# A change to a kernel

A Trainium2 kernel in raw Bass. Each change is traced through the code before it is run; then its result is given, and at the end why.

## The inputs

The reference program's inputs, by name, type and shape:

~~~text
L0_attn_x: float32 [16, 256, 128]
L0_attn_W_q: float32 [128, 1024]
L0_attn_W_k: float32 [128, 1024]
L0_attn_W_v: float32 [128, 1024]
L0_attn_W_o: float32 [1024, 128]
L0_ffn_router_w: float32 [128, 8]
L0_ffn_router_b: float32 [8]
L0_ffn_W1: float32 [8, 128, 64]
L0_ffn_b1: float32 [8, 64]
L0_ffn_W2: float32 [8, 64, 128]
L0_ffn_b2: float32 [8, 128]
L1_attn_W_qkv: float32 [128, 384]
L1_attn_b_qkv: float32 [384]
L1_attn_W_out: float32 [128, 128]
L1_attn_b_out: float32 [128]
L1_attn_rel_emb_k: float32 [129, 8]
L1_attn_rel_emb_v: float32 [129, 8]
L1_ffn_router_w: float32 [128, 8]
L1_ffn_w0_kernel: float32 [8, 128, 688]
L1_ffn_w1_kernel: float32 [8, 128, 688]
L1_ffn_wo_kernel: float32 [8, 688, 128]
~~~

## The kernel

This version passes the check below. Parts that the changes do not touch are left out, as marked.

~~~python
import concourse.bass as bass
from concourse import mybir
from contextlib import ExitStack
F32 = mybir.dt.float32
BF16 = mybir.dt.bfloat16
U32 = mybir.dt.uint32
I32 = mybir.dt.int32
ALU = mybir.AluOpType
ACT = mybir.ActivationFunctionType
AX = mybir.AxisListType
P = 128
B, T, D = 16, 256, 128
NT = B * T // P
TPG = 4
NG = NT // TPG
# ... lines 16 to 19 left out
E = 8
# ... lines 21 to 23 left out
class Pool:
# ... lines 25 to 31 left out
    def sb(self, name, shape, dt=F32):
        return self.ctx.enter_context(self.nc.sbuf_tensor(name, shape, dt))
    def ps(self, name, shape=(P, 512), dt=F32):
        return self.ctx.enter_context(self.nc.psum_tensor(name, list(shape), dt))
    def sem(self, name):
        return self.ctx.enter_context(self.nc.semaphore(name))
class Steps:
    def __init__(self, sem, base=0):
        self.sem, self.base, self.n = sem, base, 0
    def value(self):
        self.n += 1
        return self.base + self.n
def up(n):
    return max(n, 0) if isinstance(n, int) else n
# ... lines 46 to 49 left out
def constants(nc, ident, mask, iota_e, ltri, ones_bf, group_base, one, load, loaded):
    with Pool(nc) as m:
# ... lines 52 to 54 left out
        with nc.Block() as block:
# ... lines 56 to 60 left out
            def _(pool):
# ... lines 62 to 66 left out
                nc.gpsimd.iota(io[:, :], pattern=[[1, E]], base=0, channel_multiplier=0).then_inc(cs, 1)
                nc.gpsimd.iota(io_g[:, :], pattern=[[CAP, NG], [0, TPG]], base=0, channel_multiplier=0).then_inc(cs, 1)
                pool.wait_ge(cs, 7)
                nc.gpsimd.tensor_copy(group_base[:, :], io_g[:, :]).then_inc(cs, 1)
                nc.gpsimd.affine_select(out=ident[:, :], in_=ident[:, :], compare_op=ALU.not_equal, fill=1.0,
                                        base=0, pattern=[[-1, P]], channel_multiplier=1).then_inc(cs, 1)
                nc.gpsimd.affine_select(out=mask[:, 0:T], in_=mask[:, 0:T], compare_op=ALU.is_ge, fill=0.0,
                                        base=0, pattern=[[1, T]], channel_multiplier=-1).then_inc(cs, 1)
                nc.gpsimd.affine_select(out=mask[:, T:T + P], in_=mask[:, T:T + P], compare_op=ALU.is_ge, fill=0.0,
                                        base=0, pattern=[[1, P]], channel_multiplier=-1).then_inc(cs, 1)
                nc.gpsimd.affine_select(out=ltri[:, :], in_=ltri[:, :], compare_op=ALU.is_gt, fill=0.0,
                                        base=0, pattern=[[1, P]], channel_multiplier=-1).then_inc(cs, 1)
                nc.gpsimd.tensor_copy(iota_e[:, :], io[:, :]).then_inc(cs, 1)
                pool.wait_ge(cs, 13)
def norm_stage(nc, x_all, xn_all, xnT_all, ident, router, logits, tag, loaded=None, loads=0):
    with Pool(nc) as m:
# ... lines 83 to 88 left out
        ps_t = [m.ps(f"{tag}ps_t{i}") for i in range(2)]
        ps_l = [m.ps(f"{tag}ps_l{i}", (P, TPG, E)) for i in range(2)]
# ... lines 91 to 100 left out
        with nc.Block() as block:
            @block.vector
            def _(v):
# ... lines 104 to 115 left out
                done(nc.vector.tensor_tensor(rstd[:, :], mean[:, :], mean[:, :], ALU.mult))
                done(nc.vector.tensor_scalar(rstd[:, :], rstd[:, :], 0.25, EPS, ALU.mult, ALU.add))
                done(nc.vector.tensor_tensor(mean[:, :], stats[:, :, 2], stats[:, :, 5], ALU.add))
                done(nc.vector.tensor_scalar(mean[:, :], mean[:, :], 1.0 / D, None, ALU.mult))
                nc.vector.tensor_tensor(rstd[:, :], rstd[:, :], mean[:, :], ALU.add).then_inc(var_ready, 1)
                done(nc.vector.tensor_tensor(mean2[:, :], stats[:, :, 1], stats[:, :, 4], ALU.add))
                done(nc.vector.tensor_scalar(mean2[:, :], mean2[:, :], 0.5, None, ALU.mult))
                v.wait_ge(std_ready, 1)
                done(nc.vector.reciprocal(rstd[:, :], rstd[:, :]))
                def group(half):
                    g = half * 2
                    for i in range(2):
# ... lines 128 to 130 left out
                        for j in range(TPG):
                            t = (g + i) * TPG + j
                            ins = nc.vector.tensor_scalar(xn[i][:, j, :], x_all[:, bass.ds(t, 1), :],
                                                          mean2[:, bass.ds(t, 1)], rstd[:, bass.ds(t, 1)],
                                                          ALU.subtract, ALU.mult)
# ... lines 136 to 142 left out
            def _(a):
                a.wait_ge(var_ready, 1)
                nc.scalar.activation(rstd[:, :], rstd[:, :], ACT.Sqrt).then_inc(std_ready, 1)
                def group(half):
                    g = half * 2
# ... lines 148 to 154 left out
            def _(pe):
                if loaded is not None:
                    pe.wait_ge(loaded, 16 * loads)
                def group(half):
                    g = half * 2
# ... lines 160 to 173 left out
            def _(pool):
                def group(half):
                    g = half * 2
# ... lines 177 to 187 left out
def bc(ap, axis, n):
    shape = list(ap.shape)
    shape.insert(axis, n)
    return ap.unsqueeze(axis).to_broadcast(shape)
def top2_steps(nc, v, done, soft, iota_e, m, tag, exp_start, exp_done):
    shape = [P, NT, E]
    mx = m.sb(tag + "mx", [P, NT])
    done(nc.vector.reduce_max(mx[:, :], soft[:, :, :], AX.X))
    nc.vector.tensor_tensor(soft[:, :, :], soft[:, :, :], bc(mx[:, :], 2, E), ALU.subtract).then_inc(exp_start, 1)
    v.wait_ge(exp_done, 1)
    done(nc.vector.reduce_sum(mx[:, :], soft[:, :, :], AX.X))
    done(nc.vector.reciprocal(mx[:, :], mx[:, :]))
    done(nc.vector.tensor_tensor(soft[:, :, :], soft[:, :, :], bc(mx[:, :], 2, E), ALU.mult))
    picks = []
    rest = soft
    for k in range(2):
# ... lines 204 to 207 left out
        done(nc.vector.reduce_max(gate[:, :], rest[:, :, :], AX.X))
        done(nc.vector.tensor_tensor(hot[:, :, :], rest[:, :, :], bc(gate[:, :], 2, E), ALU.is_equal))
        done(nc.vector.tensor_scalar(cand[:, :, :], hot[:, :, :], -16.0, None, ALU.mult))
        done(nc.vector.tensor_tensor(cand[:, :, :], cand[:, :, :], bc(iota_e[:, :], 1, NT), ALU.add))
        done(nc.vector.tensor_reduce(idx[:, :], cand[:, :, :], AX.X, ALU.min))
        done(nc.vector.tensor_tensor(hot[:, :, :], cand[:, :, :], bc(idx[:, :], 2, E), ALU.is_equal))
        done(nc.vector.tensor_scalar(idx[:, :], idx[:, :], 16.0, None, ALU.add))
        picks.append((hot, idx, gate))
        if k == 0:
            rest = m.sb(tag + "rest", shape)
            done(nc.vector.tensor_tensor(cand[:, :, :], soft[:, :, :], hot[:, :, :], ALU.mult))
            done(nc.vector.tensor_tensor(rest[:, :, :], soft[:, :, :], cand[:, :, :], ALU.subtract))
    return picks
def ffn0_stage(nc, x_all, xnT_all, logits, router_b, W1, b1, W2, b2, ident, iota_e, attn_load, attn_loaded):
    with Pool(nc) as m:
# ... lines 223 to 233 left out
        ps_h = [m.ps(f"f0ps_h{i}") for i in range(FC0)]
        ps_w = [m.ps(f"f0ps_w{i}") for i in range(2)]
        ps_t = m.ps("f0ps_t")
        ps_y = m.ps("f0ps_y", (P, TPG, D))
# ... lines 238 to 251 left out
        with nc.Block() as block:
# ... lines 253 to 263 left out
            def _(v):
# ... lines 265 to 269 left out
                done(nc.vector.tensor_tensor(wt[:, :, :], logits[:, :, :], bc(rb[:, :], 1, NT), ALU.add))
# ... lines 271 to 273 left out
                done(nc.vector.tensor_tensor(g1[:, :], g1[:, :], den[:, :], ALU.mult))
                done(nc.vector.tensor_tensor(g2[:, :], g2[:, :], den[:, :], ALU.mult))
                done(nc.vector.tensor_tensor(hot1[:, :, :], hot1[:, :, :], bc(g1[:, :], 2, E), ALU.mult))
                done(nc.vector.tensor_tensor(hot2[:, :, :], hot2[:, :, :], bc(g2[:, :], 2, E), ALU.mult))
                nc.vector.tensor_tensor(wt[:, :, :], hot1[:, :, :], hot2[:, :, :], ALU.add).then_inc(wt_ready, 1)
                def group(g):
                    for c in range(FC0):
                        v.wait_ge(h_ready, g * FC0 + c + 1)
                        v.wait_ge(w_done, g * FC0 + c + 1)
                        nc.vector.tensor_tensor(hw[:, c, :], h[:, c, :], ps_w[c % 2][:, :], ALU.mult).then_inc(hw_ready, 1)
# ... lines 284 to 289 left out
            def _(a):
# ... lines 291 to 294 left out
                def group(g):
                    a.wait_ge(w_done, g * FC0)
                    nc.scalar.activation(wx[:, :, :, :], bc(wt[:, bass.ds(g * TPG, TPG), :], 3, FF0 // E), ACT.Copy).then_inc(wx_ready, 1)
# ... lines 298 to 305 left out
            def _(pe):
# ... lines 307 to 312 left out
                def group(g, last=False):
# ... lines 314 to 317 left out
                    for c in range(FC0):
                        if c >= 2:
                            pe.wait_ge(hw_ready, up(g * FC0 + c - 1))
# ... lines 321 to 338 left out
def attn0_stage(nc, x_all, xnT_all, w_in, w_out, loaded, mask, one, zeros, clear):
    HB = T + P
    with Pool(nc) as m:
# ... lines 342 to 349 left out
        ps_qk = m.ps("a0ps_qk", (P, 2, T))
        ps_v = m.ps("a0ps_v", (P, 2, P))
        ps_A = [m.ps(f"a0ps_A{i}") for i in range(2)]
        ps_M = [m.ps(f"a0ps_M{i}") for i in range(2)]
        ps_o = m.ps("a0ps_o")
        ps_y = m.ps("a0ps_y", (P, 2, D))
# ... lines 356 to 365 left out
        with nc.Block() as block:
# ... lines 367 to 372 left out
            def _(pool):
                def copy(dst, src):
                    return nc.gpsimd.tensor_tensor(dst, src, one[:, :].to_broadcast([P, P]) if len(dst.shape) == 2
                                                   else bc(one[:, :].to_broadcast([P, P]), 1, 2), ALU.mult)
# ... lines 377 to 388 left out
            def _(pe):
# ... lines 390 to 395 left out
                def scores(b, p):
                    pe.wait_ge(qk_ready, b * PAIRS + p + 1)
                    for h in range(2):
                        r = slice(h * DK, (h + 1) * DK)
# ... lines 400 to 415 left out
                def outputs(b, p):
                    pe.wait_ge(o_ready, b * PAIRS + p + 1)
                    pe.wait_ge(v_ready, b * PAIRS + p + 1)
                    rows = [slice(h * DK, (h + 1) * DK) for h in range(2)]
                    for h, r in enumerate(rows):
                        pe.wait_ge(M_ready, (b * PAIRS + p) * 2 + h + 1)
                        nc.tensor.matmul(ps_o[r, 0:T], vv[:, 0, r], MT[h][:, 0:T], start=True, stop=False)
                    for h, r in enumerate(rows):
# ... lines 424 to 479 left out
            def _(v):
                nc.vector.memset(zeros[:, :, :], 0.0).then_inc(zero_ready, 1)
                def batch(b):
                    with v.Fori(0, PAIRS) as p:
                        for h in range(2):
                            v.wait_ge(A_done, (b * PAIRS + p) * 2 + h + 1)
                            nc.vector.tensor_tensor(AT[h][:, :], ps_A[h][:, 0:HB], mask[:, :], ALU.mult).then_inc(A_ready, 1)
                        for h in range(2):
                            v.wait_ge(M_done, (b * PAIRS + p) * 2 + h + 1)
                            nc.vector.tensor_tensor(MT[h][:, :], ps_M[h][:, 0:HB], mask[:, :], ALU.mult).then_inc(M_ready, 1)
# ... lines 490 to 514 left out
def gate1_stage(nc, logits, iota_e, ltri, ones_bf, gates, slot_ids, send_ids, group_base):
    with Pool(nc) as m:
# ... lines 517 to 525 left out
        ps_p = [m.ps(f"g1ps_p{k}", (P, TPG, NG, E)) for k in range(2)]
# ... lines 527 to 531 left out
        with nc.Block() as block:
            @block.vector
            def _(v):
# ... lines 535 to 542 left out
                for k in range(2):
                    hot, idx, gate = picks[k]
                    v.wait_ge(place_done, k + 1)
                    done(nc.vector.tensor_copy(place[:, :, :].rearrange("p (g q) e -> p q g e", q=TPG), ps_p[k][:, :, :, :]))
                    done(nc.vector.tensor_scalar(kept[:, :, :], place[:, :, :], float(CAP), None, ALU.is_lt))
                    done(nc.vector.tensor_tensor(kept[:, :, :], kept[:, :, :], hot[:, :, :], ALU.mult))
                    if k == 0:
                        nc.vector.tensor_copy(keptb[:, :, :], kept[:, :, :]).then_inc(kept_ready, 1)
                    done(nc.vector.tensor_tensor(place[:, :, :], place[:, :, :], kept[:, :, :], ALU.mult))
                    done(nc.vector.reduce_sum(pos[:, :], place[:, :, :], AX.X))
                    done(nc.vector.reduce_sum(flat[:, :], kept[:, :, :], AX.X))
                    done(nc.vector.tensor_scalar(slot[:, :], idx[:, :], float(ET), None, ALU.mult))
                    done(nc.vector.tensor_tensor(slot[:, :], slot[:, :], pos[:, :], ALU.add))
                    done(nc.vector.tensor_tensor(slot[:, :], slot[:, :], group_base[:, :], ALU.add))
                    done(nc.vector.tensor_tensor(gates[:, k, :], gate[:, :], flat[:, :], ALU.mult))
                    done(nc.vector.tensor_tensor(pos[:, :], slot[:, :], flat[:, :], ALU.mult))
                    done(nc.vector.tensor_copy(slot_ids[:, k, :], pos[:, :]))
                    done(nc.vector.tensor_scalar(gone[:, :], flat[:, :], -DROPPED, DROPPED, ALU.mult, ALU.add))
# ... lines 561 to 568 left out
            def _(pe):
                def tiles(t, q):
                    return t[:, :, :].rearrange("p (g q) e -> p q g e", q=TPG)[:, q, :, :]
                for k in range(2):
# ... lines 573 to 575 left out
                    for q in range(TPG):
# ... lines 577 to 579 left out
                        for n, (w, src, r) in enumerate(terms):
                            ins = nc.tensor.matmul(ps_p[k][:, q, :, :], w[:, :], tiles(src, r),
                                                   start=(n == 0), stop=(n == len(terms) - 1))
                    ins.then_inc(place_done, 1)
def ffn1_stage(nc, w0_d, w1_d, wo_d, slots_dram, eo_dram, xn_all, send_ids, ident, x_all, b_out):
# ... lines 585 to 587 left out
    with Pool(nc) as m:
# ... lines 589 to 596 left out
        ps_t = [m.ps(f"f1ps_t{i}") for i in range(2)]
        ps_a = [m.ps(f"f1ps_a{i}") for i in range(2)]
        ps_b = [m.ps(f"f1ps_b{i}") for i in range(2)]
        ps_o = [m.ps(f"f1ps_o{i}", (P, GH, D)) for i in range(2)]
# ... lines 601 to 612 left out
        with nc.Block() as block:
            @block.sync
            def _(sp):
                def experts(half, r):
                    for i in range(2):
                        e = r * 2 + i
                        g = slice(half * GH, (half + 1) * GH)
                        sp.wait_ge(o_done, up(half * E + e - 1))
# ... lines 621 to 629 left out
            def _(pool):
                def experts(half, r):
                    for i in range(2):
                        e = r * 2 + i
                        pool.wait_ge(o_ready, half * E + e + 1)
                        pool.dma_start(eo_v[bass.ds(e, 1), :, half * GH:(half + 1) * GH, :], eo[i][:, :, :]).then_inc(stored[i], 16)
                scatter(nc, slots_dram, xn_all, send_ids, range(NT // 2, NT), sent)
                nc.gpsimd.tensor_tensor(x_all[:, :, :], x_all[:, :, :], bc(b_out[:, :], 1, NT), ALU.add).then_inc(biased, 1)
                pool.wait_ge(sent, 16 * NT)
                for half in range(2):
                    rolled(pool, E // 2, lambda r: experts(half, r))
# ... lines 641 to 644 left out
            def _(pe):
                def transposes(R, i):
                    pe.wait_ge(loaded[i], (R + 1) * (16 * NL))
                    pe.wait_ge(xT_ready, up(R * 2 + i - 1))
# ... lines 649 to 651 left out
                def step(R, i, last=False):
                    q = R * 2 + i
                    pe.wait_ge(xT_ready, q + 1)
                    for u in range(HC):
                        n = hrows(u)
                        pe.wait_ge(a_ready, up(q * HC + u - 1))
                        pe.wait_ge(hid_ready, up(q * HC + u - 1))
# ... lines 659 to 663 left out
                    pe.wait_ge(o_ready, up(q - 1))
# ... lines 665 to 678 left out
            def _(a):
# ... lines 680 to 682 left out
                def step(R, i, last=False):
                    q = R * 2 + i
                    for u in range(HC):
                        n = hrows(u)
                        a.wait_ge(a_done, q * HC + u + 1)
                        a.wait_ge(hid_ready, up(q * HC + u - 1))
# ... lines 689 to 702 left out
            def _(v):
                def pair(R):
                    for i in range(2):
                        q = R * 2 + i
                        for u in range(HC):
                            n = hrows(u)
                            v.wait_ge(a_ready, q * HC + u + 1)
                            v.wait_ge(b_done, q * HC + u + 1)
                            nc.vector.tensor_tensor(hid[0:n, u, :], ge[0:n, u % 2, :], ps_b[u % 2][0:n, :], ALU.mult).then_inc(hid_ready, 1)
                rolled(v, PAIRS1, pair)
def scatter(nc, slots_dram, xn_all, send_ids, tiles, sent):
    for t in tiles:
        for k in range(2):
            nc.gpsimd.indirect_dma_start(
                out=slots_dram, out_offset=bass.IndirectOffsetOnAxis(ap=send_ids[:, k, t:t + 1], axis=0),
                in_=xn_all[:, t, :], in_offset=None, bounds_check=SLOTS - 1, oob_is_err=False).then_inc(sent, 16)
H1 = 16
HP = H1 // 2
QUARTERS = 4
PQ = HP // QUARTERS
HD = D // H1
REL = 64
NREL = 2 * REL + 1
# ... lines 726 to 731 stand in the diff
QW = QUAD * HD
TAB = 2 * T - 1
STACK = 16 * PARTS * (1 + PARTS)
class Attn1Front:
    def __init__(self, m):
        self.w_in = m.sb("a1w_in", [P, 3, D])
        self.w_out = m.sb("a1w_out", [P, D])
        self.qkf = m.sb("a1qkf", [P, 2, T])
        self.low = m.sb("a1low", [P, 2, T])
        self.prt = m.sb("a1prt", [P, PARTS, 2, T], BF16)
        self.stk = [m.sb(f"a1stk{i}", [KS, 2, H1, T], BF16) for i in range(2)]
        names = ("loaded xb_ready qk_done qk_ready split parts_out stacked0 stacked1 v_done v_ready R_done R_ready "
                 "S_done S_ready P_ready T_done Ta_ready Tv_ready X_done X_ready c_done cT_ready rrep_ready "
                 "rdT_done rdT_ready y_done y_added pool_step vec_step cleared ids_ready rows_in first_added combined").split()
        names += [f"skew_out{q}" for q in range(QUARTERS)]
        names += [f"skew_in{q}" for q in range(QUARTERS)]
        self.sm = {n: m.sem("a1" + n) for n in names}
        self.stacked = [self.sm["stacked0"], self.sm["stacked1"]]
def multiply_qk(nc, front, ps_p, xnT_all, n):
    for w in range(2):
        ins = nc.tensor.matmul(ps_p[:, w, :], front.w_in[:, w, :], xnT_all[:, bass.ds(n * T, T)], start=True, stop=True)
    ins.then_inc(front.sm["qk_done"], 1)
def keep_qk(nc, act, front, ps_p, bias_q, bias_k, n):
# ... lines 755 to 757 left out
    nc.scalar.activation(qkf[:, 0, :], ps_p[:, 0, :], ACT.Identity, bias=bias_q[:, 0:1], scale=float(HD) ** -0.5)
    nc.scalar.activation(qkf[:, 1, :], ps_p[:, 1, :], ACT.Identity, bias=bias_k[:, 0:1]).then_inc(front.sm["qk_ready"], 1)
def split_qk(ops, eng, front, one, n, free, count):
    sm, prt, low = front.sm, front.prt, front.low
# ... lines 762 to 764 left out
    for k in range(PARTS):
        ins = ops.tensor_tensor(prt[:, k, :, :], src[:, :, :], bc(one[:, :].to_broadcast([P, T]), 1, 2), ALU.mult)
# ... lines 767 to 777 left out
def stack(sp, front, parts, n, par, cs=range(PARTS)):
    sp.wait_ge(front.sm["parts_out"], (n + 1) * 16)
    stk = front.stk
    k_rows = parts.rearrange("(h d) k w t -> (d k) w h t", d=HD)
    q_rows = parts.rearrange("(h d) k w t -> d k w h t", d=HD)
    for c in cs:
        rows = slice(c * PARTS * HD, (c + 1) * PARTS * HD)
        sp.dma_start(stk[par][rows, 1, :, :], k_rows[:, 1, :, :]).then_inc(front.stacked[par], 16)
        for k in range(PARTS):
            sp.dma_start(stk[par][c * PARTS * HD + k:(c + 1) * PARTS * HD:PARTS, 0, :, :],
                         q_rows[:, (k + c) % PARTS, 0, :, :]).then_inc(front.stacked[par], 16)
class TableInputs:
    LOADS = 1 + 3 + 2 + 2 + 1
    def __init__(self, m):
        self.rk = m.sb("t1rk", [HD, NREL])
        self.rv = m.sb("t1rv", [1, TAB, HD])
        self.edge_v = m.sb("t1edge_v", [P, 2, HD])
# ... lines 795 to 798 left out
def load_table_inputs(sp, tin, rel_k, rel_v, b_qkv, b_out):
# ... lines 800 to 804 left out
    load(rv[:, 0:lo, :], rel_v[0:1, :].unsqueeze(1).to_broadcast([1, lo, HD]))
    load(rv[:, lo:lo + NREL, :], rel_v.unsqueeze(0))
    load(rv[:, lo + NREL:TAB, :], rel_v[NREL - 1:NREL, :].unsqueeze(1).to_broadcast([1, TAB - lo - NREL, HD]))
    for n, row in enumerate((NREL - 1, 0)):
# ... lines 809 to 812 left out
def tables1_stage(nc, a, tin, front, xnT_all, xn_all, send_ids, ident, one, bias_q, bias_k, bias_v, rel_st, tabs, pick, fold):
    with Pool(nc) as m:
        rk, rv, edge_v, bq, bv = tin.rk, tin.rv, tin.edge_v, tin.bq, tin.bv
        rpad = m.sb("t1rpad", [HD, 2, BAND])
        rlow = m.sb("t1rlow", [HD, 2, BAND])
        parts = [m.sb(f"t1parts{i}", [HD, 2, BAND], BF16) for i in range(PARTS)]
        rvd = m.sb("t1rvd", [1, 2, TAB, HD])
        own = m.sem("t1step")
        own_p = m.sem("t1pool_step")
# ... lines 822 to 825 left out
        ps_p = m.ps("t1ps_p", (P, 2, T))
        sent = m.sem("t1sent")
        rv_dram = a["rv_table"]
        with nc.Block() as block:
            @block.sync
            def _(sp):
                to = front.sm["loaded"]
                sp.dma_start(front.w_in[:, :, :], a["L1_attn_W_qkv"].rearrange("d (w n) -> d w n", w=3)).then_inc(to, 16)
                sp.dma_start(front.w_out[:, :], a["L1_attn_W_out"]).then_inc(to, 16)
                sp.dma_start(xnT_all[:, B * T:(B + 2) * T], xnT_all[:, 0:2 * T]).then_inc(to, 16)
                sp.wait_ge(made, 1)
                for c in range(PARTS):
                    for k in range(PARTS):
                        sp.dma_start(rel_st[c * PARTS * HD + k:(c + 1) * PARTS * HD:PARTS, :, :], parts[k][:, :, :]).then_inc(moved, 16)
# ... lines 840 to 845 left out
            def _(pe):
                pe.wait_ge(front.sm["loaded"], 16 * 3)
                for n in range(2):
                    pe.wait_ge(front.sm["qk_ready"], n)
                    multiply_qk(nc, front, ps_p, xnT_all, n)
            @block.scalar
            def _(act):
                act.wait_ge(biased, 2)
                keep_qk(nc, act, front, ps_p, bias_q, bias_k, 0)
                keep_qk(nc, act, front, ps_p, bias_q, bias_k, 1)
                act.wait_ge(listed, 16)
                for n, (it, jt, ig) in enumerate(TABLES):
                    first = jt * P - (it * P + ig * GI + GI - 1) + T - 1
                    flat = rv_dram[it].rearrange("t d -> (t d)")
                    src = bass.AP(flat.tensor, flat.offset + first * HD, [[HD, P], [1, P]])
                    act.dma_start(tabs[:, n, :], src).then_inc(moved, 16)
            @block.vector
            def _(v):
# ... lines 864 to 868 left out
                nc.vector.tensor_scalar(bias_q[:, :], bq[:, 0:1], float(HD) ** -0.5, None, ALU.mult).then_inc(biased, 1)
# ... lines 870 to 873 left out
                done(nc.vector.tensor_copy(rpad[:, 0, 0:REL - 1], rpad[:, 0, REL - 1:REL].to_broadcast([HD, REL - 1])))
                done(nc.vector.tensor_copy(rpad[:, 1, NREL:BAND], rpad[:, 1, NREL - 1:NREL].to_broadcast([HD, REL - 1])))
# ... lines 876 to 878 left out
                done(nc.vector.tensor_tensor(rlow[:, :, :], rlow[:, :, :], parts[1][:, :, :], ALU.subtract))
                nc.vector.tensor_copy(parts[2][:, :, :], rlow[:, :, :]).then_inc(made, 1)
                split_qk(nc.vector, v, front, one, 0, made, 0)
                for n in range(2):
                    row = TAB - 1 if n == 0 else 0
                    ins = nc.vector.tensor_tensor(rvd[:, n, :, :], rv[:, :, :], rv[:, row:row + 1, :].to_broadcast([1, TAB, HD]), ALU.subtract)
                    done(ins)
                    done(nc.vector.tensor_tensor(bias_v[:, n, :, :], bv[:, :].rearrange("p (h d) -> p h d", h=H1),
                                                 bc(edge_v[:, n, :], 1, H1), ALU.add))
                done(nc.vector.memset(fold[:, :, :], 0.0))
                for q in range(QUAD):
                    ins = nc.vector.tensor_reduce(fold[:, q, q * HD:(q + 1) * HD],
                                                  ident[:, :].rearrange("p (r d) -> p d r", d=HD), AX.X, ALU.add)
                ins.then_inc(made, 1)
                v.wait_ge(made, 2)
                split_qk(nc.vector, v, front, one, 1, front.sm["parts_out"], 16)
# ... lines 895 to 907 stand in the diff
          for jt in range(2) if jt == it or (ig >= REL // GI if it == 0 else ig < REL // GI)]
def attn1_stage(nc, front, x_all, xnT_all, a, gates, slot_ids, ident, one, bias_q, bias_k, bias_v, rel_st, tabs, pick, fold):
    skew, parts = a["skew"], a["parts"]
    S2 = 2 * B
    LAG = 2
    RING = 4
    with Pool(nc) as m:
        w_in, w_out, prt, stk = front.w_in, front.w_out, front.prt, front.stk
        xb = m.sb("a1xb", [P, T])
        vx = m.sb("a1vx", [P, 2, 2, H1, QW])
        Rt = m.sb("a1Rt", [P, HP, BAND, 2])
        Sb = m.sb("a1Sb", [P, HP, 2 * REL + BAND, 2])
# ... lines 920 to 926 stand in the diff
        taker = m.sb("a1taker", [1, HP])
        den = [m.sb(f"a1den{i}", [P, H1]) for i in range(2)]
        rden = m.sb("a1rden", [P, H1])
        rrep = m.sb("a1rrep", [P, H1, HD])
        rdT = m.sb("a1rdT", [P, P])
        cT = m.sb("a1cT", [P, P])
# ... lines 933 to 941 stand in the diff
        stacked = [sm["stacked0"], sm["stacked1"]]
        skew_out = [sm[f"skew_out{q}"] for q in range(QUARTERS)]
        skew_in = [sm[f"skew_in{q}"] for q in range(QUARTERS)]
        last = S2 - 1
        def steps(eng, step):
            for i in range(4):
                step(0, i)
            with eng.Fori(1, B // 2) as r:
                for i in range(4):
                    step(r, i)
        def tile_of(i):
            i %= 4
            return i % 2, i // 2
        def place(h):
            return h % (2 * RING)
        def bias_of(it, hp, n):
            c0 = REL * (1 - it)
            return Sb[:, hp, c0:c0 + T, n]
        def tiles_behind(r, i):
            return 2 if not isinstance(r, int) else i
        with nc.Block() as block:
            @block.tensor
# ... lines 964 to 976 stand in the diff
                    ins.then_inc(sm["v_done"], 1)
                def rel_scores(s, it, par, hp):
                    pe.wait_ge(sm["R_ready"], s * HP + hp)
                    for n in range(2):
                        ins = nc.tensor.matmul(ps_R[:, n, :], stk[par][:, 0, 2 * hp + n, it * P:(it + 1) * P], rel_st[:, it, :],
                                               start=True, stop=True)
                    ins.then_inc(sm["R_done"], 1)
                def key_scores(s, it, par, hp):
                    pe.wait_ge(sm["S_ready"], up(s * H1 + 2 * (hp - 1)))
                    for n in range(2):
                        h = 2 * hp + n
                        ins = nc.tensor.matmul(ps_S[hp % 2][:, n, :], stk[par][:, 0, h, it * P:(it + 1) * P],
                                               stk[par][:, 1, h, :], start=True, stop=True)
                    ins.then_inc(sm["S_done"], 1)
                def transposes(s, k):
                    pe.wait_ge(sm["P_ready"], s * H1 + 2 * k + 2)
                    pe.wait_ge(sm["Ta_ready" if k % 2 == 0 else "Tv_ready"], s * 4 + k // 2)
                    for n in range(2):
                        for jt in range(2):
# ... lines 996 to 1029 stand in the diff
                    pe.wait_ge(sm["rrep_ready"], s + 1)
                    pe.wait_ge(sm["y_added"], s)
                    nc.tensor.transpose(rdT_ps, rrep[:, :, :].rearrange("p h d -> p (h d)"), ident[:, :]).then_inc(sm["rdT_done"], 1)
                def project_out(s):
                    pe.wait_ge(sm["cT_ready"], s + 1)
                    nc.tensor.matmul(y_ps, cT[:, :], w_out[:, :], start=True, stop=True).then_inc(sm["y_done"], 1)
                def step(r, i):
                    s = r * 4 + i
                    it, par = tile_of(i)
                    nit, npar = tile_of(i + 1)
                    pit = 1 - it
                    behind = tiles_behind(r, i)
                    prev_b = r * 2 + par - (1 if it == 0 else 0)
                    for hp in range(HP):
                        key_scores(s, it, par, hp)
                        if it == 1 and hp == 0:
                            pe.wait_ge(stacked[npar], (r + 1 + (1 if i == 3 else 0)) * STACK)
                        rel_scores(s + 1, nit, npar, hp)
                        if hp >= LAG:
                            transposes(s, hp - LAG)
                        elif behind >= 1:
                            transposes(s - 1, hp + HP - LAG)
                        if it == 1 and hp == 1:
                            project_qk(r * 2 + par + 2)
                        if behind >= 2 and hp == 1:
                            project_out(s - 2)
# ... lines 1056 to 1063 stand in the diff
                                folds(s - 1)
                        if it == 0 and hp == 7:
                            project_v(r * 2 + par)
                pe.wait_ge(sm["loaded"], 16 * 3)
                pe.wait_ge(stacked[0], STACK)
                for hp in range(HP):
                    rel_scores(0, 0, 0, hp)
                steps(pe, step)
                for k in range(HP - LAG, HP):
# ... lines 1073 to 1079 stand in the diff
                folds(last)
                project_out(last)
            @block.scalar
            def _(act):
                def keep_R(s, hp):
                    act.wait_ge(sm["R_done"], s * HP + hp + 1)
                    if hp % PQ == 0:
                        act.wait_ge(skew_in[hp // PQ], s * 16)
                    nc.scalar.activation(Rt[:, hp, :, :], ps_R[:, :, :].rearrange("p n c -> p c n"), ACT.Copy).then_inc(sm["R_ready"], 1)
                def exponentials(s, it, hp):
                    for h in (2 * hp, 2 * hp + 1):
                        act.wait_ge(sm["S_ready"], s * H1 + h + 1)
                        nc.scalar.activation(Pm[:, place(h), :], Pm[:, place(h), :], ACT.Exp, bias=nmx[it][:, h:h + 1], scale=-1.0,
                                             accum_out=den[it][:, h:h + 1]).then_inc(sm["P_ready"], 1)
                def keep_rdT(s):
                    act.wait_ge(sm["rdT_done"], s + 1)
                    act.wait_ge(sm["cT_ready"], s)
                    nc.scalar.activation(rdT[:, :], rdT_ps, ACT.Copy).then_inc(sm["rdT_ready"], 1)
                def keep_T(s, it, k):
                    act.wait_ge(sm["T_done"], s * HP + k + 1)
                    act.wait_ge(sm["c_done"], up(s - 1))
                    nc.scalar.activation(PT[it][:, :, 2 * k:2 * k + 2, :].rearrange("p j h i -> p h j i"), ps_T[k % 2][:, :, :, :],
                                         ACT.Copy).then_inc(sm["Ta_ready"], 1)
                def step(r, i):
                    s = r * 4 + i
                    it, par = tile_of(i)
                    behind = tiles_behind(r, i)
                    for hp in range(HP):
                        keep_R(s + 1, hp)
                        exponentials(s, it, hp)
                        if hp % 2 == 0:
                            if hp >= LAG:
                                keep_T(s, it, hp - LAG)
                            elif behind >= 1:
                                keep_T(s - 1, 1 - it, hp + HP - LAG)
                        if behind >= 1 and hp == 2:
                            keep_rdT(s - 1)
                        if it == 1 and hp == 1:
                            keep_qk(nc, act, front, ps_p, bias_q, bias_k, r * 2 + par + 2)
# ... lines 1119 to 1124 left out
            def _(v):
                def keep_v(n):
                    v.wait_ge(sm["v_done"], n + 1)
                    v.wait_ge(sm["c_done"], n * 2)
                    for tile in range(2):
                        to = vx[:, tile, :, :, :].rearrange("p j (g q) c -> p j g q c", q=QUAD)
                        src = ps_p[:, 0, :].rearrange("p (j g q d) -> p j g q d", j=2, q=QUAD, d=HD)
                        bias = bias_v[:, tile, :, :].rearrange("p (g q) d -> p g q d", q=QUAD)
                        for q in range(QUAD):
                            ins = nc.vector.tensor_tensor(to[:, :, :, q, q * HD:(q + 1) * HD], src[:, :, :, q, :],
                                                          bc(bias[:, :, q, :], 1, 2), ALU.add)
                    ins.then_inc(sm["v_ready"], 1)
                def add_scores(r, i, hp):
                    s = r * 4 + i
                    it, par = tile_of(i)
                    if hp % PQ == 0:
                        v.wait_ge(skew_in[hp // PQ], (s + 1) * 16)
                    v.wait_ge(sm["S_done"], s * HP + hp + 1)
                    v.wait_ge(sm["T_done"], up(s * HP + hp + 1 - RING))
                    nc.vector.memset(taker[:, hp:hp + 1], 0.0)
                    for n in range(2):
                        h = 2 * hp + n
                        nc.vector.tensor_tensor_reduce(out=Pm[:, place(h), :], in0=ps_S[hp % 2][:, n, :], in1=bias_of(it, hp, n),
# ... lines 1148 to 1157 stand in the diff
                    v.wait_ge(sm["y_done"], s)
                    nc.vector.tensor_tensor(cT[:, :], ctx_ps, rdT[:, :], ALU.mult).then_inc(sm["cT_ready"], 1)
                def add_y(s):
                    v.wait_ge(sm["y_done"], s + 1)
                    xs = x_all[:, bass.ds(s, 1), :]
                    nc.vector.tensor_tensor(xs, xs, y_ps.unsqueeze(1), ALU.add).then_inc(sm["y_added"], 1)
                def combine(s):
                    v.wait_ge(sm["rows_in"], (s + 1) * 32)
                    v.wait_ge(sm["y_added"], s + 1)
                    xs = x_all[:, bass.ds(s, 1), :]
                    for k in range(2):
                        if k == 1:
                            v.wait_ge(sm["first_added"], s + 1)
                        nc.vector.scalar_tensor_tensor(out=xs, in0=rows[:, k:k + 1, :], scalar=gates[:, k, bass.ds(s, 1)], in1=xs,
                                                       op0=ALU.mult, op1=ALU.add).then_inc(sm["first_added" if k == 0 else "combined"], 1)
                def invert(s, it):
                    v.wait_ge(sm["P_ready"], (s + 1) * H1)
# ... lines 1175 to 1177 left out
                    nc.vector.tensor_copy(rrep[:, :, :], bc(rden[:, :], 2, HD)).then_inc(sm["rrep_ready"], 1)
                def keep_T(s, it, k):
                    v.wait_ge(sm["T_done"], s * HP + k + 1)
                    v.wait_ge(sm["c_done"], up(s - 1))
                    nc.vector.tensor_copy(PT[it][:, :, 2 * k:2 * k + 2, :].rearrange("p j h i -> p h j i"),
                                          ps_T[k % 2][:, :, :, :]).then_inc(sm["Tv_ready"], 1)
                def step(r, i):
                    s = r * 4 + i
                    it, par = tile_of(i)
                    behind = tiles_behind(r, i)
                    for hp in range(HP):
                        add_scores(r, i, hp)
                        if hp == 0:
                            if behind >= 2:
                                divide(s - 2)
                            if it == 1:
                                keep_v(r * 2 + par)
                        if hp == 1 and behind >= 1:
                            invert(s - 1, 1 - it)
                        if hp % 2 == 1:
                            if hp >= LAG:
                                keep_T(s, it, hp - LAG)
                            elif behind >= 1:
# ... lines 1201 to 1208 stand in the diff
                nc.vector.memset(Sb[:, :, 0:REL, :], 0.0)
                nc.vector.memset(Sb[:, :, REL + BAND:2 * REL + BAND, :], 0.0).then_inc(sm["cleared"], 1)
                v.wait_ge(sm["cleared"], 1)
                steps(v, step)
                divide(last - 1)
# ... lines 1214 to 1220 stand in the diff
                add_y(last)
                combine(last)
                v.wait_ge(sm["combined"], 2 * B)
            @block.gpsimd
            def _(pool):
                def copy_x(n):
                    pool.wait_ge(sm["v_done"], n)
                    nc.gpsimd.tensor_copy(xb[:, :], xnT_all[:, bass.ds(n * T, T)]).then_inc(sm["xb_ready"], 1)
                def gather(s):
                    pool.wait_ge(sm["combined"], s)
                    nc.gpsimd.tensor_copy(ids[:, :, :], slot_ids[:, :, bass.ds(s, 1)]).then_inc(sm["ids_ready"], 1)
                    pool.wait_ge(sm["ids_ready"], s + 1)
                    nc.gpsimd.tensor_tensor(pool_taker[:, :], one[:, :], one[:, :], ALU.mult)
                    for k in range(2):
                        nc.gpsimd.indirect_dma_start(
                            out=rows[:, k, :], out_offset=None, in_=a["eo"],
                            in_offset=bass.IndirectOffsetOnAxis(ap=ids[:, k, :], axis=0)).then_inc(sm["rows_in"], 16)
# ... lines 1238 to 1252 left out
            def _(sp):
                def send_band(s, it, q):
                    ps = slice(q * PQ, (q + 1) * PQ)
                    sp.wait_ge(sm["R_ready"], s * HP + (q + 1) * PQ)
                    c0 = 0 if it == 0 else 2 * (P - 1)
                    sp.dma_start(skew[it][:, ps, c0:c0 + 2 * BAND], Rt[:, ps, :, :].rearrange("p n c h -> p n (c h)")).then_inc(skew_out[q], 16)
                def fetch_band(s, it, q):
                    ps = slice(q * PQ, (q + 1) * PQ)
                    sp.wait_ge(skew_out[q], (s + 1) * 16)
                    flat = skew[it].rearrange("i n c -> (i n c)")
                    sp.dma_start(Sb[:, ps, REL:REL + BAND, :].rearrange("p n c h -> p n (c h)"),
                                 bass.AP(flat.tensor, flat.offset + 2 * (q * PQ * PITCH + P - 1),
                                         [[2 * (HP * PITCH - 1), P], [2 * PITCH, PQ], [1, 2 * BAND]])).then_inc(skew_in[q], 16)
                def step(r, i):
# ... lines 1267 to 1269 left out
                    def fill(c):
                        if it == 0:
                            stack(sp, front, parts, r * 2 + par + 1, 1 - par, (c,))
                    fill(0)
                    send_band(s + 1, nit, 0)
                    fetch_band(s, it, 3)
                    fill(1)
                    send_band(s + 1, nit, 1)
                    fetch_band(s + 1, nit, 0)
                    fill(2)
# ... lines 1280 to 1304 left out
                sp.dma_start(out.rearrange("b (t p) d -> p (b t) d", p=P), x_all[:, :, :]).then_inc(stored, 16)
                sp.wait_ge(stored, 16)
def program(nc, a):
    with Pool(nc) as m:
        ident = m.sb("ident", [P, P])
        iota_e = m.sb("iota_e", [P, E])
        ltri = m.sb("ltri", [P, P], BF16)
        ones_bf = m.sb("ones_bf", [P, P], BF16)
        group_base = m.sb("group_base", [P, NT])
        one = m.sb("one", [P, 1])
        router = m.sb("router", [P, 2, E])
        x_all = m.sb("x_all", [P, NT, D])
        xnT_all = m.sb("xnT_all", [P, (B + 2) * T])
        gates = m.sb("gates", [P, 2, NT])
        slot_ids = m.sb("slot_ids", [P, 2, NT], U32)
        bias_q = m.sb("bias_q", [P, 1])
        bias_k = m.sb("bias_k", [P, 1])
# ... lines 1322 to 1328 stand in the diff
            zeros = t.sb("zeros", [P, SLOTS // P, ZW])
            tin = TableInputs(t)
            def prepare(sp, zeroed):
                clear_dram(sp, zeros, a["slots"], a["skew"], zeroed)
                load_table_inputs(sp, tin, a["L1_attn_rel_emb_k"], a["L1_attn_rel_emb_v"], a["L1_attn_b_qkv"], a["L1_attn_b_out"])
            with Pool(nc) as g:
                mask = g.sb("mask", [P, T + P])
                logits = g.sb("logits0", [P, NT, E])
                x_dram = a["L0_attn_x"].rearrange("b (t p) d -> p (b t) d", p=P)
                load = [(x_all[:, :, :], x_dram), (router[:, 0, :], a["L0_ffn_router_w"]), (router[:, 1, :], a["L1_ffn_router_w"])]
                x_loaded = g.sem("x_loaded")
                w_in0 = g.sb("a0w_in", [P, 3, H0 * DK])
                w_out0 = g.sb("a0w_out", [P, PAIRS, D])
                w_loaded = g.sem("a0loaded")
                constants(nc, ident, mask, iota_e, ltri, ones_bf, group_base, one, load, x_loaded)
                norm_stage(nc, x_all, None, xnT_all, ident, router[:, 0, :], logits, "n0", x_loaded, len(load))
# ... lines 1345 to 1351 left out
            with Pool(nc) as g:
# ... lines 1353 to 1357 left out
                tables1_stage(nc, a, tin, front, xnT_all, xn_all, send_ids, ident, one,
                              bias_q, bias_k, bias_v, rel_st, tabs, pick, fold)
                ffn1_stage(nc, a["L1_ffn_w0_kernel"], a["L1_ffn_w1_kernel"], a["L1_ffn_wo_kernel"], a["slots"], a["eo"],
                           xn_all, send_ids, ident, x_all, tin.b_out)
        attn1_stage(nc, front, x_all, xnT_all, a, gates, slot_ids, ident, one, bias_q, bias_k, bias_v, rel_st, tabs, pick, fold)
# ... lines 1363 to 1367 left out
def kernel(**inputs):
# ... lines 1369 to 1381 left out
    aps["rv_table"] = nc.dram_tensor("rv_table", (2, TAB, HD), F32, kind="Internal").ap()
# ... lines 1383 to 1386 left out
~~~

## The check

Each version is built for the chip and then run in the instruction-level simulator with its race detector on. The run must end, and the outputs must be finite and agree with the reference within bounds. A version can fail by a data race, a semaphore race, a deadlock, NaN or inf, wrong values, a read of memory that it has not written, or a refusal by the build. The simulator fills memory that was never written with NaN and refuses most reads of bytes that still belong to an earlier tile.

## Change 1, to the kernel above

~~~diff
--- before.py
+++ after.py
@@ -726,6 +726,8 @@
 BAND = P + REL
 PITCH = BAND + P - 1
 GI = 16
+G8 = GI // 2
+H8 = H1 // 2
 PARTS = 3
 KS = PARTS * PARTS * HD
 QUAD = 4
@@ -895,13 +897,15 @@
             @block.gpsimd
             def _(pool):
                 nc.gpsimd.memset(pick[:, :], 1.0).then_inc(own_p, 1)
-                pool.wait_ge(own_p, 1)
-                nc.gpsimd.affine_select(out=pick[:, :], in_=pick[:, :], compare_op=ALU.is_ge, fill=0.0,
-                                        base=-(GI - 1) * HD, pattern=[[HD, GI]], channel_multiplier=1).then_inc(own_p, 1)
-                pool.wait_ge(own_p, 2)
-                nc.gpsimd.affine_select(out=pick[:, :], in_=pick[:, :], compare_op=ALU.is_ge, fill=0.0,
-                                        base=GI * HD - 1, pattern=[[-HD, GI]], channel_multiplier=-1).then_inc(own_p, 1)
-                pool.wait_ge(own_p, 3)
+                for half in range(2):
+                    rows = slice(half * G8 * HD, (half + 1) * G8 * HD)
+                    pool.wait_ge(own_p, 1 + 2 * half)
+                    nc.gpsimd.affine_select(out=pick[rows, :], in_=pick[rows, :], compare_op=ALU.is_ge, fill=0.0,
+                                            base=-(G8 - 1) * HD, pattern=[[HD, G8]], channel_multiplier=1).then_inc(own_p, 1)
+                    pool.wait_ge(own_p, 2 + 2 * half)
+                    nc.gpsimd.affine_select(out=pick[rows, :], in_=pick[rows, :], compare_op=ALU.is_ge, fill=0.0,
+                                            base=G8 * HD - 1, pattern=[[-HD, G8]], channel_multiplier=-1).then_inc(own_p, 1)
+                pool.wait_ge(own_p, 5)
                 scatter(nc, a["slots"], xn_all, send_ids, range(NT // 2), sent)
                 pool.wait_ge(sent, 16 * NT)
 TABLES = [(it, jt, ig) for it in range(2) for ig in range(P // GI)
@@ -920,7 +924,7 @@
         Pm = m.sb("a1Pm", [P, 2 * RING, T])
         nmx = [m.sb(f"a1nmx{i}", [P, H1]) for i in range(2)]
         PT = [m.sb(f"a1PT{i}", [P, 2, H1, P]) for i in range(2)]
-        X = m.sb("a1X", [P, H1, P])
+        X = m.sb("a1X", [P, H8, P])
         ids = m.sb("a1ids", [P, 2, 1], U32)
         rows = m.sb("a1rows", [P, 2, D])
         pool_taker = m.sb("a1pool_taker", [P, 1])
@@ -933,9 +937,9 @@
         ps_S = [m.ps(f"a1ps_S{i}", (P, 2, T)) for i in range(2)]
         ps_R = m.ps("a1ps_R", (P, 2, BAND))
         ps_T = [m.ps(f"a1ps_T{i}", (P, 2, 2, P)) for i in range(2)]
-        ps_X0 = m.ps("a1ps_X", (P, 2, H1, GI))
+        ps_X0 = m.ps("a1ps_X", (P, 8, H8, G8))
         ps_p = m.ps("a1ps_p", (P, 2, T))
-        ps_X = [ps_X0[:, :, :, :], ps_p[:, :, :].rearrange("p n (h i) -> p n h i", h=H1)]
+        ps_X = [ps_X0[:, :, :, :], ps_p[:, :, :].rearrange("p n (m h i) -> p (n m) h i", m=4, h=H8)]
         ps_c = m.ps("a1ps_c", (P, 512))
         ctx_ps, rdT_ps, y_ps = ps_c[:, 0:P], ps_c[:, P:2 * P], ps_c[:, 2 * P:3 * P]
         sm = front.sm
@@ -964,13 +968,13 @@
             def _(pe):
                 def project_qk(n):
                     pe.wait_ge(sm["v_ready"], up(n - 1))
-                    pe.wait_ge(sm["X_ready"], up((n - 2) * 8))
+                    pe.wait_ge(sm["X_ready"], up((n - 2) * 4))
                     pe.wait_ge(sm["qk_ready"], n)
                     multiply_qk(nc, front, ps_p, xnT_all, n)
                 def project_v(n):
                     pe.wait_ge(sm["xb_ready"], n + 1)
                     pe.wait_ge(sm["qk_ready"], n + 2)
-                    pe.wait_ge(sm["X_ready"], n * 8)
+                    pe.wait_ge(sm["X_ready"], n * 4)
                     for j in range(2):
                         ins = nc.tensor.matmul(ps_p[:, 0, j * D:(j + 1) * D], xb[:, j * P:(j + 1) * P], w_in[:, 2, :],
                                                start=True, stop=True)
@@ -996,34 +1000,41 @@
                             ins = nc.tensor.transpose(ps_T[k % 2][:, n, jt, :], Pm[:, place(2 * k + n), jt * P:(jt + 1) * P], ident[:, :])
                     ins.then_inc(sm["T_done"], 1)
                 def rel_values(s, b, it, k):
-                    pe.wait_ge(sm["X_ready"], up(s * 4 + k - 1))
+                    pe.wait_ge(sm["X_ready"], up(s * 2 + k - 1))
                     if k == 1:
                         pe.wait_ge(sm["v_ready"], b + 1)
                         pe.wait_ge(sm["qk_ready"], b + 3)
                     if k == 0:
                         pe.wait_ge(sm["Ta_ready"], (s + 1) * 4)
                         pe.wait_ge(sm["Tv_ready"], (s + 1) * 4)
-                    for n in range(2):
-                        ig = 2 * k + n
+                    for n in range(8):
+                        ig, second = 4 * k + n // 2, n % 2
+                        cols = slice(0, G8 * HD) if second else slice(G8 * HD, 2 * G8 * HD)
+                        i0 = ig * GI + second * G8
                         use = [(t, jt) for t, (i2, jt, g2) in enumerate(TABLES) if (i2, g2) == (it, ig)]
                         for q, (t, jt) in enumerate(use):
-                            ins = nc.tensor.matmul(ps_X[k % 2][:, n, :, :], tabs[:, t, :], PT[it][:, jt, :, ig * GI:(ig + 1) * GI],
-                                                   start=(q == 0), stop=(q == len(use) - 1))
+                            for half in range(2):
+                                ins = nc.tensor.matmul(ps_X[k][half * G8 * HD:(half + 1) * G8 * HD, n, :, :], tabs[:, t, cols],
+                                                       PT[it][:, jt, half * H8:(half + 1) * H8, i0:i0 + G8],
+                                                       start=(q == 0), stop=(q == len(use) - 1))
                     ins.then_inc(sm["X_done"], 1)
                 def weigh(s, b, it, q):
                     if q == 0:
                         pe.wait_ge(sm["rdT_ready"], s + 1)
                         pe.wait_ge(sm["v_ready"], b + 1)
+                    if q == QUAD - 1:
+                        pe.wait_ge(sm["X_ready"], (s + 1) * 2)
                     for part in range(2):
                         for g in range(H1 // QUAD):
                             h = g * QUAD + q
                             nc.tensor.matmul(ctx_ps[g * QW:(g + 1) * QW, :], vx[:, it, part, h, :], PT[it][:, part, h, :],
                                              start=(q == 0 and part == 0), stop=False)
                 def folds(s):
-                    pe.wait_ge(sm["X_ready"], (s + 1) * 4)
                     for q in range(QUAD):
                         for g in range(H1 // QUAD):
-                            ins = nc.tensor.matmul(ctx_ps[g * QW:(g + 1) * QW, :], fold[:, q, :], X[:, g * QUAD + q, :],
+                            half = g * QUAD // H8
+                            rows = slice(half * G8 * HD, (half + 1) * G8 * HD)
+                            ins = nc.tensor.matmul(ctx_ps[g * QW:(g + 1) * QW, :], fold[rows, q, :], X[rows, g * QUAD % H8 + q, :],
                                                    start=False, stop=(q == QUAD - 1))
                     ins.then_inc(sm["c_done"], 1)
                 def reciprocals(s):
@@ -1056,8 +1067,8 @@
                         if behind >= 1:
                             if hp == 2:
                                 reciprocals(s - 1)
-                            if 2 <= hp < 6:
-                                rel_values(s - 1, prev_b, pit, hp - 2)
+                            if 2 <= hp < 6 and hp % 2 == 0:
+                                rel_values(s - 1, prev_b, pit, hp // 2 - 1)
                             if 3 <= hp < 7:
                                 weigh(s - 1, prev_b, pit, hp - 3)
                             if hp == 7:
@@ -1073,7 +1084,7 @@
                     transposes(last, k)
                 project_out(last - 1)
                 reciprocals(last)
-                for k in range(4):
+                for k in range(2):
                     rel_values(last, B - 1, 1, k)
                 for q in range(QUAD):
                     weigh(last, B - 1, 1, q)
@@ -1148,10 +1159,10 @@
                                                        scale=-1.0, scalar=3.0e38, op0=ALU.add, op1=ALU.min,
                                                        accum_out=nmx[it][:, h:h + 1]).then_inc(sm["S_ready"], 1)
                 def pick_diagonal(s, k):
-                    v.wait_ge(sm["X_done"], s * 4 + k + 1)
+                    v.wait_ge(sm["X_done"], s * 2 + k + 1)
                     v.wait_ge(sm["c_done"], s)
-                    out = X[:, :, k * 2 * GI:(k + 1) * 2 * GI].rearrange("p h (n i) -> p n h i", n=2)
-                    nc.vector.tensor_tensor(out, ps_X[k % 2], bc(bc(pick[:, :], 1, H1), 1, 2), ALU.mult).then_inc(sm["X_ready"], 1)
+                    out = X[:, :, k * 64:(k + 1) * 64].rearrange("p h (n i) -> p n h i", i=G8)
+                    nc.vector.tensor_tensor(out, ps_X[k], bc(bc(pick[:, :], 1, H8), 1, 8), ALU.mult).then_inc(sm["X_ready"], 1)
                 def divide(s):
                     v.wait_ge(sm["c_done"], s + 1)
                     v.wait_ge(sm["rdT_ready"], s + 1)
@@ -1201,8 +1212,8 @@
                                 keep_T(s - 1, 1 - it, hp + HP - LAG)
                         if hp == 1 and behind >= 2:
                             add_y(s - 2)
-                        if behind >= 1 and 3 <= hp < 7:
-                            pick_diagonal(s - 1, hp - 3)
+                        if behind >= 1 and 3 <= hp < 7 and hp % 2 == 1:
+                            pick_diagonal(s - 1, (hp - 3) // 2)
                         if hp == 7 and behind >= 2:
                             combine(s - 2)
                 nc.vector.memset(vx[:, :, :, :, :], 0.0)
@@ -1214,7 +1225,7 @@
                 invert(last, 1)
                 keep_T(last, 1, HP - 1)
                 add_y(last - 1)
-                for k in range(4):
+                for k in range(2):
                     pick_diagonal(last, k)
                 combine(last - 1)
                 divide(last)
@@ -1322,7 +1333,7 @@
         bias_v = m.sb("bias_v", [P, 2, H1, HD])
         rel_st = m.sb("rel_st", [KS, 2, BAND], BF16)
         tabs = m.sb("tabs", [P, len(TABLES), P])
-        pick = m.sb("pick", [P, GI])
+        pick = m.sb("pick", [P, G8])
         fold = m.sb("fold", [P, QUAD, QW])
         front = Attn1Front(m)
         with Pool(nc) as t:
~~~

### Trace

1. The hunks, in order.
- Constants: `G8 = 8`, `H8 = 8`. With `HD = 8`, `G8 * HD = 64` and `QW = 32`.
- `tables1_stage`: `pick` is built in two 64-partition halves; `own_p` ends at 5.
- `X` becomes `[P, 8, P]`.
- `ps_X0` becomes `(P, 8, 8, 8)`; the `ps_p` view becomes `p (n m) h i`.
- `project_qk`, `project_v`: `X_ready` thresholds use 4 in place of 8.
- `rel_values`: two calls a step, matmuls onto 64-partition halves of `ps_X[k]`.
- `weigh` gains `X_ready >= (s + 1) * 2` at `q == 3`; `folds` loses its wait and reads `fold[rows]`, `X[rows]`.
- PE and vector schedules and tails: k in 0..1. `pick_diagonal` uses `X_done >= s*2+k+1`.
- `pick` becomes `[P, 8]`.

2. `pick`. The memset gives `own_p` 1. Half 0 waits for 1 and 2 and raises it to 3; half 1 waits for 3 and 4 and raises it to 5; the last wait is 5. Each wait value has one producer. With the channel c counted from the slice start, the first select keeps `c + 8i - 56 >= 0` and the second keeps `63 - 8i - c >= 0`, so column i keeps rows 56-8i..63-8i. The repeated `base` needs a slice-relative channel; the Trainium skill does not say how `affine_select` counts it. An absolute count would leave half 1 all zero, a wrong value seen only at the end.

3. Shapes. `ps_X0` holds 512 fp32 per partition, one bank; the bank count is unchanged. The view of `ps_p` is 2·256 = (2·4)·8·8. In `pick_diagonal`, `out` is `[P, 8, 8, 8]` and the broadcast `pick` is `[P, 8, 8, 8]`. One input is PSUM, one SBUF. `X` shrinks and is written in both column halves before `folds`.

4. Layout. `tabs[j, t, c*8+d]` holds table row `first + j + c`, with `first` built on `i = ig*16 + 15`, so c = 15 - i_local. For `second = 1`, i_local = 8 + i gives c = 7 - i, columns 0:64. For `second = 0`, c = 15 - i, columns 64:128, locally 7 - i. Both match `pick` rows (7-i)·8. The `X` column is `k*64 + n*8 + i`; the query is `(4k + n//2)*16 + (n%2)*8 + i = 64k + 8n + i`. They agree. In `folds`, g = 0, 1, 2, 3 gives head index 0+q, 4+q, 0+q, 4+q with half 0, 0, 1, 1, which is head `4g + q`. `fold[p, q, 8q+d]` is 1 where p mod 8 = d, valid on either half.

5. Accumulation bits in `ps_X[k]`. Does one half's `start=True` spoil the other's group? The Trainium skill, PSUM — Partial Sum Buffer, says the first matmul clears bits over the bank only on the quadrants it writes. Half 0 writes quadrants 0-1, half 1 quadrants 2-3. For a two-table `ig` the order is h0 start, h1 start, h0 add, h1 add. The next n starts after group n has finished, and only bits are cleared. The sums stand.

6. `X_done` and `X_ready` rise 2 per step. `rel_values(S, k=0)` waits `2S - 1`, which is pick (S-1, 0), the last reader of `ps_X0`. For k = 1 it waits `2S`, pick (S-1, 1), the last reader of `ps_p` as `ps_X[1]`. `project_v(n)` runs at s = 2n, hp 7, after `rel_values(2n-1, 1)`; `n*4 = 2(2n-1) + 2` is pick (2n-1, 1). `project_qk(b+2)` runs at s = 2b+1, hp 1; `4b` is pick (2b-1, 1), and `rel_values(2b, 1)` comes later at hp 4 behind `qk_ready >= b + 3`. Both rescaled counts name the right reader.

7. Cycles. Step s, PE: rel k=0 at hp 2, k=1 at hp 4, `weigh` q=3 at hp 6 waits for `X_ready >= 2s`. Vector picks at hp 3 and hp 5 need `X_done` from PE hp 2 and 4, and `add_scores` hp 5 needs `key_scores` hp 5, all ahead of PE's hp 6 wait. In the tail, s = 31: PE waits 61, 62, then 64; vector picks need `X_done` 63 and 64, given by the two `rel_values`. No loop forms.

8. The moved wait. `folds` now has no wait; the wait sits before `weigh` q=3 on the same queue. Matmuls start in program order, so the folds at hp 7 start after the wait has passed. Their reads of `X` are ordered. The overwrite of `X` by the next pick waits `c_done >= s`, raised by the last fold.

9. The folds as TensorE instructions. Before the change `fold[:, q, :]` and `X[:, ...]` spanned 128 partitions: contraction 128, output 32 partitions, a single row tile with four column tiles. Now the contraction is 64. Operands start at partition 0 for g = 0, 1 and at partition 64 for g = 2, 3. The Trainium skill, TensorE: Matmul & The Clock Gate, states that the row tile position follows the operands' start partition and that matmuls on different row groups run concurrently. The sequence for q = 0 is: g0 row tile 0, output partitions 0-31; g1 row tile 0, 32-63; g2 row tile 64, 64-95; g3 row tile 64, 96-127; then q = 1, g0 row tile 0 again. All sixteen write `ctx_ps = ps_c[:, 0:P]`, one bank.

10. Is anything between g1 and g2, or between g3 and the next g0? The loop has no `wait_ge` and no increment until `ins.then_inc(sm["c_done"], 1)` on the last matmul. The Trainium skill, PSUM — Partial Sum Buffer, quotes the vendor: different column tiles may use one bank at once, different row tiles may not, and software must synchronise them. Its measured collision was within one bank and quadrant; here the two row tiles write different quadrants, so the measured case is not this one, but the quoted rule is stated per bank and is broken. The preceding `weigh` matmuls, 128 rows, write the same quadrants, with `key_scores`, `rel_scores` and transposes between. The first `folds(0)` runs at step s = 1, hp 7.

11. `rel_values` operands: `tabs[:, t, cols]` and `PT` span 128 partitions; only the output is split, at 0 and 64, so these are column tiles, which may share a bank.

12. Weighing. Counts, layout, accumulation bits and waits close. Two items remain: the channel count of step 2, which would show only in final values, and the unsynchronised row-tile writes into `ps_c` of step 10, met on every schedule at the first `folds`. The doubt is whether disjoint quadrants are accepted; if so the version likely passes, with `pick` half 1 as the next risk. The forecast is a PSUM bank conflict between TensorE writes from different row tiles, reported as a data race.

Verdict before the run: it fails with a data race (chance of passing: 45 in 100).

### Result

The version passed the check. It also gave the right result on a Trainium2 chip.

## Why change 1 passed

A near version failed with a data race:

~~~text
PsumBankConflict: PSUM bank conflict (core 0): PE WRITE(a1ps_c) and the earlier PE WRITE(a1ps_c) both use PSUM bank 7, partitions 0-31, and nothing orders them: the earlier instruction is PE instruction #3918 and engine PE is only synchronized with PE instructions through #3897. PSUM collision: two Tensor Engine matmuls from different row tiles (stationary operands at SBUF partitions 0 and 64, tiling mode 64x32) write the same PSUM bank quadrant (partitions 0-31 and 0-31) without ordering. The PE array runs different row tiles of one tiling mode concurrently; on trn2 this is NRT error 1004 (PSUM_COLLISION) at 4 or more fp32 columns per matmul and silently wrong sums at 1-2 columns.
[cut]
~~~

From that version to this one (the hunks that bear on the fault; 7 others are left out):

~~~diff
--- before.py
+++ after.py
@@ -1007,12 +1008,13 @@
                         pe.wait_ge(sm["Ta_ready"], (s + 1) * 4)
                         pe.wait_ge(sm["Tv_ready"], (s + 1) * 4)
-                    for n in range(4):
-                        ig = 4 * k + n
+                    for n in range(8):
+                        ig, second = 4 * k + n // 2, n % 2
+                        cols = slice(0, G8 * HD) if second else slice(G8 * HD, 2 * G8 * HD)
+                        i0 = ig * GI + second * G8
                         use = [(t, jt) for t, (i2, jt, g2) in enumerate(TABLES) if (i2, g2) == (it, ig)]
                         for q, (t, jt) in enumerate(use):
                             for half in range(2):
-                                cols = slice(half * GH1 * HD, (half + 1) * GH1 * HD)
-                                i0 = ig * GI + (1 - half) * GH1
-                                ins = nc.tensor.matmul(ps_X[k][cols, n, :, :], tabs[:, t, cols], PT[it][:, jt, :, i0:i0 + GH1],
+                                ins = nc.tensor.matmul(ps_X[k][half * G8 * HD:(half + 1) * G8 * HD, n, :, :], tabs[:, t, cols],
+                                                       PT[it][:, jt, half * H8:(half + 1) * H8, i0:i0 + G8],
                                                        start=(q == 0), stop=(q == len(use) - 1))
                     ins.then_inc(sm["X_done"], 1)
@@ -1027,12 +1031,10 @@
                                              start=(q == 0 and part == 0), stop=False)
                 def folds(s):
-                    pe.wait_ge(sm["X_ready"], (s + 1) * 2)
                     for q in range(QUAD):
                         for g in range(H1 // QUAD):
-                            to = ctx_ps[g * QW:(g + 1) * QW, :].rearrange("p (n s i) -> p n s i", s=2, i=GH1)
-                            for half in range(2):
-                                rows = slice(half * GH1 * HD, (half + 1) * GH1 * HD)
-                                ins = nc.tensor.matmul(to[:, :, 1 - half, :], fold[rows, q, :], X[rows, g * QUAD + q, :, :],
-                                                       start=False, stop=(q == QUAD - 1))
+                            half = g * QUAD // H8
+                            rows = slice(half * G8 * HD, (half + 1) * G8 * HD)
+                            ins = nc.tensor.matmul(ctx_ps[g * QW:(g + 1) * QW, :], fold[rows, q, :], X[rows, g * QUAD % H8 + q, :],
+                                                   start=False, stop=(q == QUAD - 1))
                     ins.then_inc(sm["c_done"], 1)
                 def reciprocals(s):
~~~

The weak place is `folds`. `fold[rows, q, :]` and `X[rows, ...]` now span 64 partitions, starting at 0 or 64. Two row tiles therefore write the `ps_c` bank with no wait between them.

The message gives the deciding rule: unordered matmuls from different row tiles of one tiling mode may not write one bank quadrant. The Trainium skill, PSUM — Partial Sum Buffer, measures the same case per bank and quadrant. Its vendor quote is wider and forbids the whole bank, so that quote goes further than the message.

`half = g * QUAD // H8` keeps this version right. It gives 0, 0, 1, 1, so row tile 0 writes only partitions 0-63 of `ctx_ps` and row tile 64 only 64-127. `rel_values` allows this by splitting heads, `PT[it][:, jt, half * H8:(half + 1) * H8, ...]`.

The near version split queries instead and ran `for half in range(2)` inside each g. Both row tiles wrote `to[:, :, 1 - half, :]`, which is one quadrant at different columns. The message reports partitions 0 and 64, mode 64x32, `a1ps_c`, partitions 0-31. That is likely the g = 0 pair, with #3918 as its first matmul.

The chip run was right with one bank shared on disjoint quadrants. That agrees with the narrower rule without measuring overlap.

The trace in hindsight. Step 10 went wrong. It noted that the row tiles "write different quadrants, so the measured case is not this one", then ruled that "the quoted rule is stated per bank and is broken". It assumed the vendor's wording decides the check. The same page defines a collision by bank and quadrant and measures the TensorE case that way. Step 9's own list showed that no quadrant gets both row tiles. Step 12 kept this as a doubt and still forecast a data race.

Step 10's "`key_scores`, `rel_scores` and transposes between" holds only in the loop. In the tail, `weigh(last, B - 1, 1, q)` leads straight to `folds(last)`. Those matmuls contract 128 rows, which is another tiling mode and lies outside the message's rule.

Step 2's concern about `pick` is not a fault of the passing version: the right results imply a slice-relative channel count. The semaphore counts in steps 6 and 7 recount correctly.

To carry over. When a change cuts a matmul's contraction below 128 partitions, list each matmul's operand start partition beside its output bank and 32-partition quadrant. The collision that the check reports needs two unordered row tiles of one tiling mode on the same bank and quadrant, and different columns did not prevent the report in the near version.
